# A change to a kernel

A Trainium2 kernel in raw Bass. Each change is traced through the code before it is run; then its result is given, and at the end why.

## The inputs

From the reference program:

~~~python
kernel_name = 'mk_decoder_postln_d2_seqx_r2_1117a1'
~~~

The reference program's inputs, by name, type and shape:

~~~text
x: float32 [8, 100, 512]
ctx_1024: float32 [8, 722, 512]
mask_BxS2_ik0: int32 [8, 722]
L0_attn_lmlg: float32 [512]
L0_attn_theta: float32 [512]
L0_attn_last_conv_init: float32 [512]
L0_xattn_Wq: float32 [512, 512]
L0_xattn_bq: float32 [512]
L0_xattn_Wk: float32 [512, 512]
L0_xattn_bk: float32 [512]
L0_xattn_Wv: float32 [512, 512]
L0_xattn_bv: float32 [512]
L0_xattn_Wo: float32 [512, 512]
L0_xattn_bo: float32 [512]
L0_ffn_U1: float32 [512, 128]
L0_ffn_V1: float32 [128, 2048]
L0_ffn_b1: float32 [2048]
L0_ffn_U2: float32 [2048, 128]
L0_ffn_V2: float32 [128, 512]
L0_ffn_b2: float32 [512]
L1_attn_Wq: float32 [512, 512]
L1_attn_Wk: float32 [512, 512]
L1_attn_Wv: float32 [512, 512]
L1_attn_Wo: float32 [512, 512]
L1_attn_gn_weight: float32 [512]
L1_attn_gn_bias: float32 [512]
L1_xattn_Wq: float32 [512, 512]
L1_xattn_Wkv: float32 [512, 1024]
L1_xattn_Wproj: float32 [512, 512]
L1_xattn_bproj: float32 [512]
L1_ffn_w1_w: float32 [2048, 512]
L1_ffn_w1_s: float32 [2048]
L1_ffn_w2_w: float32 [2048, 512]
L1_ffn_w2_s: float32 [2048]
L1_ffn_h1_w: float32 [2048, 2048]
L1_ffn_h1_s: float32 [2048]
L1_ffn_h2_w: float32 [2048, 2048]
L1_ffn_h2_s: float32 [2048]
L1_ffn_w3_w: float32 [512, 2048]
L1_ffn_w3_s: float32 [512]
~~~

## The kernel

This version passes the check below. Parts that the changes do not touch are left out, as marked.

~~~python
import concourse.bass as bass
from concourse import mybir
from contextlib import ExitStack
from collections import namedtuple
NB, T, D = 8, 100, 512
KEYS = 722
H, HD = 16, 32
P = 128
C = D // P
TOK = NB * T
HALF = TOK // 2
G = H // C
# ... lines 13 to 17 left out
KA = 512
HALVES = ((0, 362), (362, KEYS - 362))
PIECES = ((0, KA), (KA, KEYS - KA))
KC = 128
NKC = -(-KEYS // KC)
# ... lines 23 to 29 left out
for _n, _k in COLUMNS:
    COL_AT[_n] = sum(k for _, k in COLUMNS[:len(COL_AT)])
NCOL = sum(k for _, k in COLUMNS)
LN_CONV, LN_ATT0, LN_FFN0, LN_RET, LN_ATT1, LN_FFN1 = (NB * i for i in range(6))
BLOCKS = {}
_n = 0
for _name, _k in [("wk0", 2), ("wv0", 2), ("wq0", 2), ("wo0", 2), ("u1", 1), ("v1", 2), ("u2", 2), ("v2", 1),
                  ("rq", 2), ("rk", 2), ("rv", 2), ("ro", 2), ("wk1", 2), ("wv1", 2), ("wq1", 2), ("wo1", 2),
                  ("w12", M), ("h1", 2 * M), ("h2", 2 * M), ("w3", 2 * C)]:
    BLOCKS[_name] = _n
    _n += _k
Pair = namedtuple("Pair", "hi lo")
# ... lines 42 to 47 stand in the diff
R_UNITS = 4 * C
def key_rows(j):
    return min(KC, KEYS - j * KC)
def decoder_kernel(nc, d):
    fp32, f32r, i32 = mybir.dt.float32, mybir.dt.float32r, mybir.dt.int32
    ACT, ALU, AX = mybir.ActivationFunctionType, mybir.AluOpType, mybir.AxisListType
    top = [-(-nc.sbuf_base // 64) * 64]
    LIMIT = nc.sbuf_usable_end
    def at(name, shape, dt):
        n = 4
        for x in shape[1:]:
            n *= x
        t = nc.alloc_sbuf_tensor_at(name, shape, dt, offset=top[0])
        top[0] += -(-n // 32) * 32
        assert top[0] <= LIMIT, (name, top[0], LIMIT)
        return t
# ... lines 64 to 66 left out
    with ctx:
# ... lines 68 to 70 left out
        x_res = at("x_res", [T, NB, D], fp32)
        ident = at("ident", [P, P], fp32)
        cols = at("cols", [P, NCOL], fp32)
        y = at("y", [T, 2, D], fp32)
# ... lines 75 to 79 left out
        shared_end = top[0]
        xT = pair("xT", [P, C, TOK])
        resid = at("resid", [T, 2, D], fp32)
        rows = at("rows", [T, 3, D], fp32)
        sel = at("sel", [H, C, P], fp32)
        phase_at = top[0]
        wkv_at = top[0]
        wk, wv = pair("wk", [P, C, D]), pair("wv", [P, C, D])
        wqo_at = top[0]
        wqo = pair("wqo", [P, C, D])
        craw_at = top[0]
        ctx_raw = at("ctx_raw", [P, 2, KEYS], fp32)
        cT_at = top[0]
        cT = pair("cT", [P, C, KEYS])
        vv_at = top[0]
        vv = pair("vv", [P, NKC, D])
# ... lines 96 to 101 stand in the diff
        mask_raw = at("mask_raw", [T, KEYS], i32)
        rsum = at("rsum", [T, H], fp32)
        rinv = at("rinv", [T, P], fp32)
        nmax = at("nmax", [T, 2], fp32)
        pmax = at("pmax", [T, 2], fp32)
# ... lines 107 to 109 left out
        top[0] = shared_end
# ... lines 111 to 113 left out
        assert top[0] <= shared_end + 2 * 4 * C * TOK
        top[0] = conv_at
# ... lines 116 to 120 left out
        top[0] = shared_end
        acc = at("acc", [P, C, TOK], fp32)
        top[0] = wkv_at
        v1, u2 = pair("v1", [P, FF]), pair("u2", [P, M, RANK])
        assert top[0] <= wqo_at
        top[0] = cT_at
        u1, v2 = pair("u1", [P, C, RANK]), pair("v2", [P, D])
        f_p, f_q = pair("f_p", [P, TOK]), pair("f_q", [P, TOK])
        assert top[0] <= vv_at
        top[0] = vv_at
        f_act, f_g = at("f_act", [P, 4, HALF], fp32), pair("f_g", [P, 4, HALF])
        assert top[0] <= kT_at
        top[0] = wkv_at
        qk = [at("q_rope", [P, C, TOK], fp32), at("k_rope", [P, C, TOK], fp32)]
        kb, xb = pair("kb", [P, C, T]), pair("xb", [P, C, T])
        assert top[0] <= wqo_at
        top[0] = wqo_at
        rqo = pair("rqo", [P, C, D])
        assert top[0] <= craw_at
        ctab, stab = at("ctab", [P, T], fp32), at("stab", [P, T], fp32)
        rotm = at("rotm", [P, P], fp32)
        assert top[0] <= cT_at
        top[0] = cT_at
        qbd = pair("qbd", [P, C, G, T])
        vb = pair("vb", [T, D])
        r_o, r_oT = at("r_o", [P, C, T], fp32), pair("r_oT", [P, C, T])
        assert top[0] <= vv_at
        top[0] = vv_at
        decay = at("decay", [T, H, T], fp32)
        p_raw, pb = at("p_raw", [T, 2, G * T], fp32), pair("pb", [T, 2, G * T])
        gd, gsq = at("gd", [T, D], fp32), at("gsq", [T, D], fp32)
        gsum, gneg, gvar = (at(n, [T, H], fp32) for n in ("gsum", "gneg", "gvar"))
        gsum2, geps, groot = (at(n, [T, H], fp32) for n in ("gsum2", "geps", "groot"))
        assert top[0] <= kT_at
        top[0] = kT_at
        rk, rv = pair("rk", [P, C, D]), pair("rv", [P, C, D])
        cosx, sinx = at("cosx", [P, 2, HALF], fp32), at("sinx", [P, 2, HALF], fp32)
        top[0] = shared_end
# ... lines 159 to 164 left out
        psS = [ps("psS0", 2 * KA), ps("psS1", 2 * KA)]
        psT = ps("psT", 2 * KA)
        psO = ps("psO", KA)
        psJ = ps("psJ", KA)
        ln_bank = [psO[:, :], psJ[:, :]]
        bank4 = [t[:, i:i + KA] for i in (0, KA) for t in psS]
        tx_bank = bank4
        bank4b = [psT[:, 0:KA], psT[:, KA:2 * KA], psO[:, :], psJ[:, :]]
        consts_in, conv_in, x_in, small_ready = sem("consts_in"), sem("conv_in"), sem("x_in"), sem("small_ready")
        raw_in = [sem("raw_in0"), sem("raw_in1")]
        w_hi, w_split = sem("w_hi"), sem("w_split")
        dve_chain, act_chain = sem("dve_chain"), sem("act_chain")
        ln_in, ln_y, ln_stat, ln_mv = sem("ln_in"), sem("ln_y"), sem("ln_stat"), sem("ln_mv")
        ln_eps, ln_rstd, ln_x = sem("ln_eps"), sem("ln_rstd"), sem("ln_x")
        tx_mm, tx_hi, tx_lo = sem("tx_mm"), sem("tx_hi"), sem("tx_lo")
        conv_done = sem("conv_done")
        out_done = sem("out_done")
# ... lines 182 to 188 stand in the diff
        R = sems("ret_", "tables_in q_mm q_raw rot_mm cos sin rope zero kb_hi k_ready x_ready q_hi q_ready v_mm v_hi "
                         "v_lo s_mm decayed p_hi p_lo pv_mm g_sum g_mean g_dev g_sq g_sum2 g_eps g_root g_norm to_mm "
                         "o_affine o_hi o_lo")
        E = sems("ffn1_", "blk_used w_mm silu gated g_hi g_lo m_mm act conv_hi conv_lo")
        mx_raw, apart = sem("mx_raw"), sem("apart")
        def wait(eng, s, v):
            if isinstance(v, int) and v <= 0:
                return
            eng.wait_ge(s, v)
        def wait_apart(eng, s, v):
            wait(eng, s, v)
            if not isinstance(v, int):
                eng.sem_inc(apart, 1)
        def block_parts(name, i, w):
            n = BLOCKS[name] + i
            tall = w.hi.shape[1] if len(w.hi.shape) == 3 else 1
            wide = min(BLK, w.hi.shape[-1] * tall)
            src = raw[:, n % 2, 0:wide]
            if len(w.hi.shape) == 2:
                sl = slice(wide * i, wide * (i + 1))
                return w.hi[:, sl], w.lo[:, sl], src
            k = wide // w.hi.shape[-1]
            sl = slice(k * i, k * (i + 1))
            return w.hi[:, sl, :], w.lo[:, sl, :], src.rearrange("p (a b) -> p a b", a=k)
# ... lines 213 to 223 left out
        def _(sp):
            def blocks(name, k0, k):
                for i in range(k0, k0 + k):
                    n = BLOCKS[name] + i
                    wait(sp, w_split, n - 1)
                    sp.dma_start(raw[:, n % 2, :], d[name][i]).then_inc(raw_in[n % 2], 16)
            def context(a, b, cs):
                for c in cs:
# ... lines 232 to 237 stand in the diff
                    with nc.sync.Fori(1, NB) as b:
                        context(a, b, range(C))
                        sp.wait_ge(a.mask_done, b)
                        sp.dma_start(mask_raw[:, :], d["mask"][bass.ds(b, 1), :].broadcast_to([T, KEYS]))\
                          .then_inc(a.mask_in, 16)
                else:
                    with nc.sync.Fori(1, NB) as b:
                        context(a, b, range(C))
            sp.dma_start(cols[:, :], d["cols"]).then_inc(conv_in, 16)
            sp.dma_start(kvec[:, :, :], d["kvec"]).then_inc(conv_in, 16)
            blocks("wk0", 0, 2)
# ... lines 249 to 260 stand in the diff
            for n, k in (("u1", 1), ("v1", 2), ("u2", 2), ("v2", 1), ("rq", 2), ("rk", 2), ("rv", 2)):
                blocks(n, 0, k)
            sp.wait_ge(F.h_mm, 2 * M)
            sp.wait_ge(F.acc_mm, 2 * M)
            for t, n in ((ctab, "cos"), (stab, "sin"), (rotm, "rotm"), (decay, "decay")):
                sp.dma_start(t[:], d[n]).then_inc(R.tables_in, 16)
# ... lines 267 to 276 stand in the diff
                for e in range(2):
                    sp.wait_ge(w_split, 2 * i + (BLOCKS["w12"] + e - 1))
                    sp.dma_start(raw[:, e, :], d["ffn"][bass.ds(2 * i + e, 1)].rearrange("a p n -> (a p) n"))\
                      .then_inc(raw_in[e], 16)
            for b in range(NB):
                sp.wait_ge(ln_x, LN_LAST + b + 1)
                sp.dma_start(d["out"][b], x_res[:, b, :]).then_inc(out_done, 16)
            sp.wait_ge(out_done, 16 * NB)
        @block.gpsimd
        def _(pool):
            def split_lo(name, i, w):
                n = BLOCKS[name] + i
                hi, lo, src = block_parts(name, i, w)
                pool.wait_ge(w_hi, n + 1)
# ... lines 291 to 297 stand in the diff
                nc.gpsimd.tensor_tensor(qs.lo[:, :, :], q_all[:, :, bass.ds(b * T, T)], qs.hi[:, :, :], ALU.subtract)\
                  .then_inc(a.qs_done, 1)
            def mask_bias(a, b):
                wait_apart(pool, a.mask_in, 16 * (b + 1))
                wait_apart(pool, a.maxed, H * b)
                nc.gpsimd.tensor_scalar(maskb[:, :], mask_raw[:, :], 0.0, MASKED, ALU.is_equal, ALU.mult)\
                  .then_inc(a.mask_done, 1)
            def root(n, s):
                wait_apart(pool, ln_mv, n + 1)
                nc.gpsimd.tensor_scalar(veps[:, s, :], mv[:, s, 1:2], EPS, None, ALU.add).then_inc(ln_eps, 1)
                wait_apart(pool, ln_eps, n + 1)
                nc.gpsimd.tensor_tensor(rstd[:, s, :], veps[:, s, :], mhalf[0:T, 0:1], ALU.pow).then_inc(ln_rstd, 1)
            def add_bias(row, b, s, n, done):
                wait_apart(pool, ln_y, n - (0 if s is None else 1))
                s = s or 0
                nc.gpsimd.tensor_tensor(resid[:, s, :], x_res[:, b, :],
                                        rows[:, row, :], ALU.add).then_inc(done, 1)
            def attention(L, row, base):
                a = A[L]
                def batch(b, last, first=False):
                    if not first:
                        root(base + b - 1, 0)
                    if not last:
# ... lines 321 to 323 left out
                        if L == 1:
                            mask_bias(a, b + 1)
                    elif L == 0:
# ... lines 327 to 333 left out
                root(base + NB - 1, 0)
# ... lines 335 to 339 left out
            for i in range(2):
                split_lo("wv0", i, wv)
# ... lines 342 to 344 left out
            for b in range(NB):
                root(LN_CONV + b, b % 2)
            pool.wait_ge(conv_done, C * (NB + 1))
            nc.gpsimd.memset(p[:, :, KEYS:PK], 0.0).then_inc(A[0].pad_done, 1)
# ... lines 349 to 356 left out
            for b in range(NB):
                add_bias(1, b, b % 2, LN_FFN0 + b, ffn0_resid)
                root(LN_FFN0 + b, b % 2)
# ... lines 360 to 383 left out
            def keys_lo(b):
                wait_apart(pool, R.kb_hi, b + 1)
                nc.gpsimd.tensor_tensor(kb.lo[:, :, :], qk[1][:, :, bass.ds(b * T, T)], kb.hi[:, :, :], ALU.subtract)\
                  .then_inc(R.k_ready, 1)
            def retention_pool(b, front, back, norm2):
# ... lines 389 to 402 stand in the diff
            retention_pool(0, True, False, False)
            retention_pool(1, True, True, False)
            with nc.gpsimd.Fori(2, NB - 1) as b:
                retention_pool(b, True, True, True)
            retention_pool(NB - 1, True, True, True)
            retention_pool(NB, False, True, True)
            for i in range(2):
                split_lo("wk1", i, wk)
            retention_pool(NB + 1, False, False, True)
            for i in range(2):
                split_lo("wv1", i, wv)
            for i in range(2):
                split_lo("wq1", i, wqo)
            pool.wait_ge(ln_in, LN_RET + NB)
            mask_bias(A[1], 0)
            nc.gpsimd.memset(p[:, :, KEYS:PK], 0.0).then_inc(A[1].pad_done, 1)
# ... lines 419 to 423 left out
            def ffn_lo(i):
                for e in range(2):
                    wait_apart(pool, w_hi, 2 * i + (BLOCKS["w12"] + e + 1))
                    nc.gpsimd.tensor_tensor(fw.lo[:, e, :], raw[:, e, :], fw.hi[:, e, :], ALU.subtract)\
                      .then_inc(w_split, 1)
# ... lines 429 to 431 left out
            for b in range(NB):
                root(LN_FFN1 + b, b % 2)
        @block.scalar
        def _(act):
            def transposed_hi(n, b):
                act.wait_ge(tx_mm, n + 1)
                nc.scalar.activation(xT.hi[:, :, b * T:(b + 1) * T],
                                     tx_bank[n % 4][:, 0:C * T].rearrange("p (c t) -> p c t", c=C), ACT.Copy)\
                  .then_inc(tx_hi, 1)
            def weights_hi(name, i, w):
                n = BLOCKS[name] + i
                hi, _, src = block_parts(name, i, w)
# ... lines 444 to 453 stand in the diff
            def queries(a, bias):
                for i in range(2 * C):
                    m, h = i // 2, i % 2
                    act.wait_ge(a.q_mm, i + 1)
                    src = psS[i % 2][:, (i // 2 % 2) * KA:(i // 2 % 2) * KA + HALF]
                    dst = q_all[:, m, h * HALF:(h + 1) * HALF]
                    if bias:
                        nc.scalar.activation(dst, src, ACT.Identity, bias=att_bq[:, m:m + 1], scale=SCALE)\
                          .then_inc(a.q_done, 1)
                    else:
                        nc.scalar.activation(dst, src, ACT.Copy, scale=SCALE).then_inc(a.q_done, 1)
            def keys_hi(L, b, g, i):
                a = A[L]
                k0, kn = HALVES[i]
                act.wait_ge(a.k_mm, 8 * b + 2 * g + i + 1)
                dst = kT.hi[:, g % 2, k0:k0 + kn]
                if L == 0:
                    nc.scalar.activation(dst, psJ[:, 0:kn], ACT.Identity, bias=col("bk", g)).then_inc(a.k_hi, 1)
                else:
                    nc.scalar.activation(dst, psJ[:, 0:kn], ACT.Copy).then_inc(a.k_hi, 1)
            def values_hi(a, b, j):
                act.wait_ge(a.v_mm, NKC * b + j + 1)
# ... lines 476 to 478 left out
                nc.scalar.activation(vv.hi[0:n, j, :], psS[j % 2][0:n, 0:D], ACT.Copy).then_inc(a.v_hi, 1)
            def attention(L):
                a = A[L]
                def exps(b, h):
                    act.wait_ge(a.maxed, H * b + h + 1)
                    src = psS[h % 2][0:T, 0:KEYS] if L == 0 else p[:, h % 2, 0:KEYS]
                    nc.scalar.activation(p[:, h % 2, 0:KEYS], src, ACT.Exp, bias=nmax[:, h % 2:h % 2 + 1],
                                         accum_out=rsum[:, h:h + 1]).then_inc(a.exped, 1)
                def probs_hi(b, h):
# ... lines 488 to 491 left out
                    for i in range(2):
                        nc.scalar.activation(
                            pT.hi[:, pr % 2, HK * i:HK * i + HK, (h % 2) * T:(h % 2 + 1) * T],
                            psT[:, KA * i:KA * i + HK * T].rearrange("p (k t) -> p k t", k=HK), ACT.Copy)\
                          .then_inc(a.pt_hi, 1)
                def batch(b, last):
                    for t in range(H + 1):
# ... lines 499 to 503 left out
                        if i < 2 and g < C and t < 12:
                            keys_hi(L, b, g, i)
                        if t >= H - 1 and not last:
                            keys_hi(L, b + 1, 0, t - H + 1)
                        if 10 <= t < 10 + C and not last:
                            context_hi(a, b + 1, t - 10)
                        if L == 0 and last and 10 <= t < 10 + len(FFN0_BLOCKS):
                            if t == 10:
                                act.wait_ge(a.v_mm, NKC * NB)
                                act.wait_ge(a.k_mm, 2 * C * NB)
                            n, i = FFN0_BLOCKS[t - 10]
                            weights_hi(n, i, FFN0_W[n])
# ... lines 516 to 520 left out
                    nc.scalar.activation(rT[:, :], psT[0:H, 0:T], ACT.Copy).then_inc(a.rt_copied, 1)
# ... lines 522 to 524 left out
                    act.wait_ge(a.o_biased if L == 0 else a.o_scaled, b + 1)
                    nc.scalar.activation(oT.hi[:, :, :], oraw[:, :, :], ACT.Copy).then_inc(a.o_hi, 1)
# ... lines 527 to 529 left out
                if L == 0:
# ... lines 531 to 537 left out
            for i in range(2):
                weights_hi("wk0", i, wk)
# ... lines 540 to 546 left out
            for i in range(2):
                weights_hi("wv0", i, wv)
            for i in range(2):
                keys_hi(0, 0, 0, i)
            for i in range(2):
                weights_hi("wq0", i, wqo)
            for j in range(NKC):
                values_hi(A[0], 0, j)
            for b in range(NB):
                act.wait_ge(ln_in, LN_CONV + b + 1)
                wait(act, ln_x, LN_CONV + b - 1)
                nc.scalar.activation(y[:, b % 2, :], ln_bank[b % 2][0:T, :], ACT.Copy).then_inc(ln_y, 1)
# ... lines 559 to 561 left out
            nc.scalar.activation(att_bq[:, :], cols4("bq", C), ACT.Copy, scale=SCALE).then_inc(act_chain, 1)
            act.wait_ge(act_chain, 4)
            queries(A[0], True)
            act.wait_ge(A[0].q_done, 2 * C)
            queries_hi(A[0], 0)
            for i in range(2):
                weights_hi("wo0", i, wqo)
            attention(0)
            act.wait_ge(ln_in, LN_ATT0 + NB)
            for i in range(2):
                weights_hi("rq", i, rqo)
            for b in range(NB):
                transposed_hi(LN_ATT0 + b, b)
            for i in range(2):
                weights_hi("rk", i, rk)
            for h in range(2):
                act.wait_ge(F.p_mm, h + 1)
                nc.scalar.activation(f_p.hi[:, h * HALF:(h + 1) * HALF], bank4[2 * h][:, 0:HALF], ACT.Copy)\
                  .then_inc(F.p_hi, 1)
            for u in range(2 * M):
# ... lines 582 to 585 left out
                if u in (8, 16):
                    weights_hi("rv", u // 8 - 1, rv)
            for h in range(2):
                act.wait_ge(F.acc_mm, 2 * M - 1 + h)
                nc.scalar.activation(f_q.hi[:, h * HALF:(h + 1) * HALF], bank4[2 * h][:, 0:HALF], ACT.Copy)\
# ... lines 591 to 593 left out
            for u in range(R_UNITS):
                m, h = u // 2 % C, u % 2
                act.wait_ge(R.q_mm, u + 1)
                nc.scalar.activation(qk[u // (2 * C)][:, m, h * HALF:(h + 1) * HALF], bank4[u % 4][:, 0:HALF],
                                     ACT.Copy).then_inc(R.q_raw, 1)
            def operands_hi(b):
                ts = bass.ds(b * T, T)
                wait_apart(act, R.v_mm, b)
                nc.scalar.activation(xb.hi[:, :, :], xT.hi[:, :, ts], ACT.Copy)
                nc.scalar.activation(xb.lo[:, :, :], xT.lo[:, :, ts], ACT.Copy).then_inc(R.x_ready, 1)
                wait_apart(act, R.s_mm, C * b)
                for j in range(G):
                    r = slice(HD * j, HD * (j + 1))
                    last = nc.scalar.activation(qbd.hi[r, :, j, :], qk[0][r, :, ts], ACT.Copy)
                last.then_inc(R.q_hi, 1)
                nc.scalar.activation(kb.hi[:, :, :], qk[1][:, :, ts], ACT.Copy).then_inc(R.kb_hi, 1)
            def probs_hi(b, g):
                act.wait_ge(R.decayed, C * b + g + 1)
                wait(act, R.pv_mm, C * b + g - 1)
                nc.scalar.activation(pb.hi[:, g % 2, :], p_raw[:, g % 2, :], ACT.Copy).then_inc(R.p_hi, 1)
            def ffn_hi(i, e):
                act.wait_ge(raw_in[e], 16 * i + 16 * (BLOCKS["w12"] // 2 + 1))
                nc.scalar.activation(fw.hi[:, e, :], raw[:, e, :], ACT.Copy).then_inc(w_hi, 1)
            def retention_act(b, front, back):
                if front:
                    act.wait_ge(R.v_mm, b + 1)
                    wait(act, R.pv_mm, C * b)
                    nc.scalar.activation(vb.hi[:, :], psT[0:T, 0:D], ACT.Copy).then_inc(R.v_hi, 1)
                    for g in range(3):
                        probs_hi(b, g)
                    if not (isinstance(b, int) and b == NB - 1):
                        operands_hi(b + 1)
                    probs_hi(b, 3)
                if back:
                    act.wait_ge(R.to_mm, b)
                    wait(act, R.o_lo, b - 1)
                    for c in range(C):
                        last = nc.scalar.activation(r_o[:, c, :], psJ[:, c * T:(c + 1) * T], ACT.Identity,
                                                    bias=col("gnb", c), scale=col("gnw", c))
                    last.then_inc(R.o_affine, 1)
                    act.wait_ge(R.o_affine, b)
                    nc.scalar.activation(r_oT.hi[:, :, :], r_o[:, :, :], ACT.Copy).then_inc(R.o_hi, 1)
            act.wait_ge(R.rope, R_UNITS)
            act.wait_ge(R.zero, 2)
            operands_hi(0)
            for i in range(2):
                weights_hi("ro", i, rqo)
            retention_act(0, True, False)
# ... lines 642 to 659 stand in the diff
                values_hi(A[1], 0, j)
            queries(A[1], False)
            act.wait_ge(A[1].q_done, 2 * C)
            queries_hi(A[1], 0)
            for i in range(2):
                weights_hi("wo1", i, wqo)
# ... lines 666 to 682 left out
            for stage, (name, steps, func) in enumerate((("h1s", M, ACT.Gelu), ("h2s", M, ACT.Gelu),
                                                         ("w3s", C, ACT.Copy))):
                if stage:
                    act.wait_ge(E.m_mm, 2 * M * stage)
                    act.wait_ge(E.act, 2 * M * stage)
                    for k in range(M):
                        nc.scalar.activation(hid.hi[:, k, :], h_act[:, k, :], ACT.Copy).then_inc(E.conv_hi, 1)
# ... lines 690 to 710 left out
        def _(dve):
# ... lines 712 to 716 left out
            def norm_stats(n, s, src):
                nc.vector.bn_stats(stats[:, s, :], src).then_inc(ln_stat, 1)
                wait_apart(dve, ln_stat, n + 1)
                nc.vector.bn_aggr(mv[:, s, :], stats[:, s, :]).then_inc(ln_mv, 1)
            def norm_apply(n, s, src, b):
                dve.wait_ge(ln_rstd, n + 1)
                nc.vector.tensor_scalar(x_res[:, b, :], src,
                                        mv[:, s, 0:1], rstd[:, s, :], ALU.subtract, ALU.mult).then_inc(ln_x, 1)
            def transposed_lo(n, b):
                dve.wait_ge(tx_hi, n + 1)
                sl = slice(b * T, (b + 1) * T)
                nc.vector.tensor_tensor(xT.lo[:, :, sl],
                                        tx_bank[n % 4][:, 0:C * T].rearrange("p (c t) -> p c t", c=C),
                                        xT.hi[:, :, sl], ALU.subtract).then_inc(tx_lo, 1)
            def keys_lo(L, b, g, i):
                a = A[L]
                k0, kn = HALVES[i]
                dve.wait_ge(a.k_hi, 8 * b + 2 * g + i + 1)
                hi, lo = kT.hi[:, g % 2, k0:k0 + kn], kT.lo[:, g % 2, k0:k0 + kn]
                if L == 0:
                    nc.vector.scalar_tensor_tensor(lo, psJ[:, 0:kn], col("bk", g), hi, ALU.add, ALU.subtract)\
                      .then_inc(a.k_lo, 1)
                else:
                    nc.vector.tensor_tensor(lo, psJ[:, 0:kn], hi, ALU.subtract).then_inc(a.k_lo, 1)
            def values_lo(a, b, j):
                dve.wait_ge(a.v_hi, NKC * b + j + 1)
                n = key_rows(j)
                nc.vector.tensor_tensor(vv.lo[0:n, j, :], psS[j % 2][0:n, 0:D], vv.hi[0:n, j, :], ALU.subtract)\
                  .then_inc(a.v_lo, 1)
            def attention(L, base):
                a = A[L]
                def head_max(b, h):
                    wait_apart(dve, a.s_mm, H * b + h + 1)
                    m = nmax[:, h % 2:h % 2 + 1]
                    if L == 0:
                        nc.vector.tensor_reduce(m, psS[h % 2][0:T, 0:KEYS], AX.X, ALU.max, negate=True)\
                          .then_inc(a.maxed, 1)
                    else:
                        if h == 0:
                            wait_apart(dve, a.mask_done, b + 1)
                        nc.vector.tensor_tensor_reduce(out=p[:, h % 2, 0:KEYS], in0=psS[h % 2][0:T, 0:KEYS],
# ... lines 758 to 763 left out
                def probs_lo(b, h):
                    pr = h // 2
                    for i in range(2):
                        dve.wait_ge(a.pt_hi, 2 * (H * b + h) + i + 1)
                        sl = (slice(None), pr % 2, slice(HK * i, HK * i + HK), slice((h % 2) * T, (h % 2 + 1) * T))
                        nc.vector.tensor_tensor(pT.lo[sl],
                                                psT[:, KA * i:KA * i + HK * T].rearrange("p (k t) -> p k t", k=HK),
                                                pT.hi[sl], ALU.subtract).then_inc(a.pt_lo, 1)
# ... lines 772 to 780 left out
                def batch(b, last, first=False):
# ... lines 782 to 823 left out
                    dve.wait_ge(ln_in, base + b + 1)
# ... lines 825 to 833 left out
                norm_apply(base + NB - 1, 0, y[:, 0, :], NB - 1)
# ... lines 835 to 865 left out
            for k in range(1, NB):
# ... lines 867 to 870 left out
                if k in (4, 5):
                    keys_lo(0, 0, 0, k - 4)
# ... lines 873 to 880 left out
            for b in range(NB):
                dve.wait_ge(ln_y, LN_CONV + b + 1)
                norm_stats(LN_CONV + b, b % 2, y[:, b % 2, :])
                if b >= 1:
                    norm_apply(LN_CONV + b - 1, (b - 1) % 2, y[:, (b - 1) % 2, :], b - 1)
            norm_apply(LN_CONV + NB - 1, (NB - 1) % 2, y[:, (NB - 1) % 2, :], NB - 1)
# ... lines 887 to 891 left out
            def norm(n, b, s, src, other):
                dve.wait_ge(ln_in, n + 1)
                dve.wait_ge(ln_x, n - 1 if s is not None else n)
                s = s or 0
                nc.vector.tensor_tensor(y[:, s, :], src, other, ALU.add).then_inc(ln_y, 1)
                dve.wait_ge(ln_y, n + 1)
                norm_stats(n, s, y[:, s, :])
            def norms(base, bank, other, before, transposed=False):
                for b in range(NB):
                    before(b)
                    norm(base + b, b, b % 2, bank(b), other(b))
                    if b >= 1:
                        norm_apply(base + b - 1, (b - 1) % 2, y[:, (b - 1) % 2, :], b - 1)
                    if transposed and b >= 4:
                        transposed_lo(base + b - 4, b - 4)
                norm_apply(base + NB - 1, (NB - 1) % 2, y[:, (NB - 1) % 2, :], NB - 1)
# ... lines 908 to 910 left out
            for h in range(2):
                dve.wait_ge(F.p_hi, h + 1)
                sl = slice(h * HALF, (h + 1) * HALF)
                nc.vector.tensor_tensor(f_p.lo[:, sl], bank4[2 * h][:, 0:HALF], f_p.hi[:, sl], ALU.subtract)\
                  .then_inc(F.p_lo, 1)
            for u in range(2 * M):
# ... lines 917 to 920 left out
                nc.vector.tensor_tensor(f_g.lo[:, u % 4, :], f_act[:, u % 4, :], f_g.hi[:, u % 4, :], ALU.subtract)\
                  .then_inc(F.h_lo, 1)
            for h in range(2):
                dve.wait_ge(F.q_hi, h + 1)
                sl = slice(h * HALF, (h + 1) * HALF)
                nc.vector.tensor_tensor(f_q.lo[:, sl], bank4[2 * h][:, 0:HALF], f_q.hi[:, sl], ALU.subtract)\
# ... lines 927 to 937 left out
            def query_blocks_lo(b):
                ts = bass.ds(b * T, T)
                dve.wait_ge(R.q_hi, b + 1)
                for j in range(G):
                    r = slice(HD * j, HD * (j + 1))
                    last = nc.vector.tensor_tensor(qbd.lo[r, :, j, :], qk[0][r, :, ts], qbd.hi[r, :, j, :],
                                                   ALU.subtract)
# ... lines 945 to 950 stand in the diff
                    wait(dve, R.p_lo, C * b + g - 1)
                    nc.vector.tensor_tensor(p_raw[:, g % 2, :], bank4[g][0:T, 0:G * T],
                                            decay[:, G * g:G * (g + 1), :].rearrange("t h s -> t (h s)"), ALU.mult)\
                      .then_inc(R.decayed, 1)
                def p_lo(g):
                    dve.wait_ge(R.p_hi, C * b + g + 1)
                    nc.vector.tensor_tensor(pb.lo[:, g % 2, :], p_raw[:, g % 2, :], pb.hi[:, g % 2, :], ALU.subtract)\
                      .then_inc(R.p_lo, 1)
                if back:
                    dve.wait_ge(R.pv_mm, C * b)
                    nc.vector.tensor_reduce(gsum[:, :], heads(psO[0:T, 0:D]), AX.X, ALU.add).then_inc(R.g_sum, 1)
                    dve.wait_ge(R.g_sum, b)
                    nc.vector.tensor_scalar(gneg[:, :], gsum[:, :], -1.0 / HD, None, ALU.mult).then_inc(R.g_mean, 1)
# ... lines 964 to 980 stand in the diff
                if front:
                    decayed(2)
                    p_lo(1)
                if back:
# ... lines 985 to 990 stand in the diff
                    if not (isinstance(b, int) and b == NB - 1):
                        query_blocks_lo(b + 1)
                    p_lo(3)
                if back:
                    dve.wait_ge(R.o_hi, b)
                    nc.vector.tensor_tensor(r_oT.lo[:, :, :], r_o[:, :, :], r_oT.hi[:, :, :], ALU.subtract)\
                      .then_inc(R.o_lo, 1)
            query_blocks_lo(0)
            retention_dve(0, True, False, False)
            retention_dve(1, True, True, False)
            with nc.vector.Fori(2, NB - 1) as b:
# ... lines 1002 to 1016 stand in the diff
            for b in range(NB):
                transposed_lo(LN_ATT1 + b, b)
            def gate(i, q, first=False):
                dve.wait_ge(E.silu, 4 * i + q + 1)
# ... lines 1021 to 1025 left out
            def gate_parts(i, q):
# ... lines 1027 to 1030 left out
                nc.vector.tensor_tensor(hid.lo[sl], gated[:, q % 2, :], hid.hi[sl], ALU.subtract).then_inc(E.g_lo, 1)
# ... lines 1032 to 1038 left out
            for k in range(2 * M):
                dve.wait_ge(E.conv_hi, k + 1)
                nc.vector.tensor_tensor(hid.lo[:, k % M, :], h_act[:, k % M, :], hid.hi[:, k % M, :], ALU.subtract)\
                  .then_inc(E.conv_lo, 1)
            norms(LN_FFN1, lambda b: ln_bank[b % 2][0:T, :], lambda b: x_res[:, b, :], lambda b: None)
        @block.tensor
        def _(pe):
            def keys(a, b, g, i):
                k0, kn = HALVES[i]
                wait(pe, a.k_lo, 8 * b + 2 * g + i)
                for c in range(C):
                    sl = slice(P * g, P * (g + 1))
                    mm = three(psJ[:, 0:kn], (wk.hi[:, c, sl], wk.lo[:, c, sl]),
                               (cT.hi[:, c, k0:k0 + kn], cT.lo[:, c, k0:k0 + kn]), c == 0, c == C - 1)
                mm.then_inc(a.k_mm, 1)
            def values(a, b, j):
                if j < 2:
                    wait(pe, a.exped, H * b)
                else:
                    pe.wait_ge(a.v_lo, NKC * b + j - 1)
                n, k0 = key_rows(j), KC * j
                for c in range(C):
                    mm = three(psS[j % 2][0:n, 0:D], (cT.hi[:, c, k0:k0 + n], cT.lo[:, c, k0:k0 + n]),
                               (wv.hi[:, c, :], wv.lo[:, c, :]), c == 0, c == C - 1)
                mm.then_inc(a.v_mm, 1)
            def transpose_x(n, b):
                pe.wait_ge(ln_x, n + 1)
                wait(pe, tx_lo, n - 3)
                for c in range(C):
                    mm = nc.tensor.transpose(tx_bank[n % 4][:, c * T:(c + 1) * T], x_res[:, b, c * P:(c + 1) * P],
                                             ident[0:T, 0:T])
                mm.then_inc(tx_mm, 1)
            def queries(a, w):
                for i in range(2 * C):
                    m, h = i // 2, i % 2
                    wait(pe, a.q_done, i - 3)
                    out = psS[i % 2][:, (i // 2 % 2) * KA:(i // 2 % 2) * KA + HALF]
# ... lines 1076 to 1079 left out
                    mm.then_inc(a.q_mm, 1)
            def attention(L, base):
                a = A[L]
                def scores(b, h):
                    g, j = divmod(h, G)
                    if h == 0:
                        pe.wait_ge(a.qs_done, b + 1)
                    if j == 0:
                        pe.wait_ge(a.k_lo, 8 * b + 2 * g + 2)
                    if h < 2:
                        pe.wait_ge(a.v_lo, NKC * (b + 1))
# ... lines 1091 to 1097 left out
                def transposes(b, h):
# ... lines 1099 to 1102 left out
                    for k in range(NKC):
                        mm = nc.tensor.transpose(psT[:, KA * (k // HK) + T * (k % HK):KA * (k // HK) + T * (k % HK) + T],
# ... lines 1105 to 1117 left out
                def batch(b, last):
                    for t in range(H + 1):
# ... lines 1120 to 1126 left out
                        if i < 2 and g < C and t < 12:
                            keys(a, b, g, i)
                        if t >= H - 1 and not last:
                            if t == H - 1:
                                pe.wait_ge(a.ctx_split, C * (b + 2))
                            keys(a, b + 1, 0, t - H + 1)
# ... lines 1133 to 1139 left out
                    nc.tensor.transpose(psT[:, 0:T], rinv[:, :], ident[0:T, 0:T]).then_inc(a.rt_mm, 1)
# ... lines 1141 to 1149 left out
                    if isinstance(b, int) and b == 0:
                        pe.wait_ge(w_split, BLOCKS[("wo0", "wo1")[L]] + 2)
# ... lines 1152 to 1155 left out
                    mm.then_inc(ln_in, 1)
# ... lines 1157 to 1162 left out
            pe.wait_ge(w_split, 2)
            pe.wait_ge(A[0].ctx_split, C)
            for i in range(2):
                keys(A[0], 0, 0, i)
            pe.wait_ge(w_split, 4)
# ... lines 1168 to 1170 left out
            for b in range(NB):
# ... lines 1172 to 1174 left out
                if b == 1:
                    pe.wait_ge(A[0].k_lo, 2)
# ... lines 1177 to 1179 left out
                mm.then_inc(ln_in, 1)
            for b in range(NB):
                if b == 0:
                    pe.wait_ge(A[0].v_lo, NKC)
                transpose_x(LN_CONV + b, b)
            pe.wait_ge(tx_lo, NB)
            pe.wait_ge(w_split, BLOCKS["wq0"] + 2)
# ... lines 1187 to 1189 left out
            pe.wait_ge(w_split, BLOCKS["v2"] + 1)
# ... lines 1191 to 1211 left out
            for b in range(NB + 3):
                if b < NB:
                    wait(pe, ln_y, LN_FFN0 + b - 1)
                    tk = slice(b * T, (b + 1) * T)
                    three(ln_bank[b % 2][0:T, :], (f_q.hi[:, tk], f_q.lo[:, tk]), (v2.hi[:, :], v2.lo[:, :]),
                          True, True).then_inc(ln_in, 1)
# ... lines 1218 to 1220 left out
            pe.wait_ge(w_split, BLOCKS["rk"] + 2)
            pe.wait_ge(R.tables_in, 64)
            for u in range(R_UNITS + 1):
                if u < R_UNITS:
# ... lines 1225 to 1231 left out
                    mm.then_inc(R.q_mm, 1)
# ... lines 1233 to 1240 left out
            def retention_pe(b, front, back):
                if front:
                    pe.wait_ge(R.x_ready, b + 1)
                    wait(pe, R.v_lo, b)
                    for c in range(C):
                        mm = three(psT[0:T, 0:D], (xb.hi[:, c, :], xb.lo[:, c, :]), (rv.hi[:, c, :], rv.lo[:, c, :]),
                                   c == 0, c == C - 1)
                    mm.then_inc(R.v_mm, 1)
# ... lines 1249 to 1254 left out
                def weighted(g):
                    pe.wait_ge(R.p_lo, C * b + g + 1)
                    if g == 0:
                        wait(pe, R.g_dev, b)
                        pe.wait_ge(R.v_lo, b + 1)
# ... lines 1260 to 1264 left out
                if front:
                    weighted(0)
                    weighted(1)
                if back:
# ... lines 1269 to 1272 left out
                if front:
                    weighted(2)
                    weighted(3)
                if back:
                    pe.wait_ge(R.o_lo, b)
                    wait(pe, ln_y, LN_RET + b - 1)
                    for c in range(C):
                        mm = three(psT[0:T, KA:KA + D], (r_oT.hi[:, c, :], r_oT.lo[:, c, :]),
                                   (rqo.hi[:, c, :], rqo.lo[:, c, :]), c == 0, c == C - 1)
                    mm.then_inc(ln_in, 1)
            pe.wait_ge(R.sin, R_UNITS)
            pe.wait_ge(w_split, BLOCKS["rv"] + 2)
            retention_pe(0, True, False)
# ... lines 1286 to 1299 stand in the diff
            pe.wait_ge(A[1].v_lo, NKC)
            pe.wait_ge(w_split, BLOCKS["wq1"] + 2)
            queries(A[1], wqo)
            attention(1, LN_ATT1)
            pe.wait_ge(tx_lo, LN_ATT1 + NB)
            def gate_units(i):
                for e in range(2):
                    pe.wait_ge(w_split, 2 * i + (BLOCKS["w12"] + e + 1))
                    for h in range(2):
                        q, tk = 2 * e + h, slice(h * HALF, (h + 1) * HALF)
                        if not isinstance(i, int):
# ... lines 1311 to 1322 left out
            for stage, (name, steps) in enumerate((("h1", M // 2), ("h2", M // 2), ("w3", C // 2))):
                def step(i, stage=stage, name=name):
                    for o in range(2):
                        for e in range(2):
                            pe.wait_ge(w_split, 4 * i + (BLOCKS[name] + 2 * o + e + 1))
                            if e == 0 and (stage or not isinstance(i, int)):
# ... lines 1329 to 1346 left out
            for b in range(NB):
# ... lines 1348 to 1351 left out
                mm.then_inc(ln_in, 1)
def kernel(**inputs):
# ... lines 1354 to 1358 left out
    def halves(w):
        return np.ascontiguousarray(feats(w, D).reshape(P, 2, BLK).transpose(1, 0, 2))
# ... lines 1361 to 1367 left out
    x = f["x"].reshape(TOK, D)
    arrays = {}
    arrays["xT"] = np.ascontiguousarray(x.T.reshape(C, P, TOK).transpose(1, 0, 2))
    arrays["ctxT"] = np.ascontiguousarray(f["ctx_1024"].reshape(NB * KEYS, D).T.reshape(C, P, NB * KEYS))
# ... lines 1372 to 1380 left out
    arrays["wk1"], arrays["wv1"] = halves(f["L1_xattn_Wkv"][:, :D]), halves(f["L1_xattn_Wkv"][:, D:])
    for n, m in (("rq", "Wq"), ("rk", "Wk"), ("rv", "Wv"), ("ro", "Wo")):
        arrays[n] = halves(f["L1_attn_" + m].T)
    for n, m in (("bo", "L0_xattn_bo"), ("b2", "L0_ffn_b2"), ("bproj", "L1_xattn_bproj")):
        arrays[n] = f[m].reshape(1, D)
# ... lines 1386 to 1415 left out
    d["out"] = nc.dram_tensor("out_dram", (NB, T, D), mybir.dt.float32, kind="ExternalOutput").ap()
# ... lines 1417 to 1419 left out
~~~

## The check

Each version is built for the chip and then run in the instruction-level simulator with its race detector on. The run must end, and the outputs must be finite and agree with the reference within bounds. A version can fail by a data race, a semaphore race, a deadlock, NaN or inf, wrong values, a read of memory that it has not written, or a refusal by the build. The simulator fills memory that was never written with NaN and refuses most reads of bytes that still belong to an earlier tile. The race detector takes semaphore waits and drains, with what follows from them, as order. Queue order serves between TensorE's matmuls and transposes, except in the row-tile case below; on another engine it does not order a compute instruction's write after an earlier compute instruction's read, whatever the distance. It also counts as data races, when nothing orders them, two engines on one PSUM bank and 32-partition quadrant, reads included; two matmuls from different row tiles of one tiling mode into one bank and quadrant; and two Pool instructions in which different Q7 cores both read or both write the same 16 partitions, the cores being counted from each operand's start partition. A wait on an engine's compute instruction covers its earlier compute instructions. Most reads of SBUF or PSUM bytes last written under another tensor's name are refused, padding included.

## Change 1, to the kernel above

~~~diff
--- before.py
+++ after.py
@@ -42,6 +42,7 @@
 LN_LAST = LN_FFN1
 CH_DEC, CH_ANG = 7, 16
 MASKED = -1e38
+EARLY = NB - 2
 LOWEST = -3e38
 FFN_PAIRS = M // 2 + 2 * M + C
 FFN0_BLOCKS = [("u1", 0), ("v1", 0), ("v1", 1), ("u2", 0), ("u2", 1), ("v2", 0)]
@@ -96,6 +97,9 @@
         kT_at = top[0]
         kT = pair("kT", [P, 2, KEYS])
         conv_at = top[0]
+        top[0] = kT_at
+        ctx_more = at("ctx_more", [P, 2, KEYS], fp32)
+        top[0] = conv_at
         q_all = at("q_all", [P, C, TOK], fp32)
         p = at("p", [T, 2, PK], fp32)
         maskb = at("maskb", [T, KEYS], fp32)
@@ -182,7 +186,7 @@
         ffn0_resid = sem("ffn0_resid")
         def sems(prefix, names):
             return namedtuple("Sems", names)(*[sem(prefix + n) for n in names.split()])
-        A = [sems(f"att{L}_", "ctx_in0 ctx_in1 ctx_hi ctx_split k_mm k_hi k_lo v_mm v_hi v_lo q_mm q_done qs_hi qs_done "
+        A = [sems(f"att{L}_", "ctx_in0 ctx_in1 more_in ctx_hi ctx_split k_mm k_hi k_lo v_mm v_hi v_lo q_mm q_done qs_hi qs_done "
                               "s_mm maxed exped t_mm pt_hi pt_lo pv_mm o_copied rinv_done rt_mm rt_copied rb_mm "
                               "o_scaled o_biased o_hi o_lo resid_done mask_in mask_done pad_done") for L in range(2)]
         F = sems("ffn0_", "p_mm p_hi p_lo h_mm h_act h_hi h_lo acc_mm q_hi q_lo")
@@ -232,6 +236,9 @@
                     wait(sp, a.ctx_split, 4 * b + c - 1)
                     sp.dma_start(ctx_raw[:, c % 2, :], d["ctxT"][c, :, bass.ds(b * KEYS, KEYS)])\
                       .then_inc((a.ctx_in0, a.ctx_in1)[c % 2], 16)
+            def context_more(a):
+                for c in range(2, C):
+                    sp.dma_start(ctx_more[:, c % 2, :], d["ctxT"][c, :, 0:KEYS]).then_inc(a.more_in, 16)
             def attention_loads(L):
                 a = A[L]
                 if L == 1:
@@ -249,12 +256,12 @@
             context(A[0], 0, (0,))
             sp.dma_start(cin[:, :, :], d["xT"]).then_inc(x_in, 16)
             context(A[0], 0, (1,))
+            context_more(A[0])
             sp.dma_start(ident[:, :], d["ident"]).then_inc(consts_in, 16)
             sp.dma_start(sel[:, :, :], d["sel"]).then_inc(consts_in, 16)
             for i, n in enumerate(("bo", "b2", "bproj")):
                 sp.dma_start(rows[:, i, :], d[n][:, :].broadcast_to([T, D])).then_inc(consts_in, 16)
             blocks("wv0", 0, 2)
-            context(A[0], 0, (2, 3))
             blocks("wq0", 0, 2)
             blocks("wo0", 0, 2)
             attention_loads(0)
@@ -267,10 +274,10 @@
             blocks("ro", 0, 2)
             sp.wait_ge(R.rope, R_UNITS)
             context(A[1], 0, (0, 1))
+            context_more(A[1])
             sp.dma_start(mask_raw[:, :], d["mask"][0:1, :].broadcast_to([T, KEYS])).then_inc(A[1].mask_in, 16)
             for n in ("wk1", "wv1", "wq1"):
                 blocks(n, 0, 2)
-            context(A[1], 0, (2, 3))
             blocks("wo1", 0, 2)
             attention_loads(1)
             with nc.sync.Fori(0, FFN_PAIRS) as i:
@@ -291,7 +298,8 @@
                 nc.gpsimd.tensor_tensor(lo, src, hi, ALU.subtract).then_inc(w_split, 1)
             def context_lo(a, b, c):
                 wait_apart(pool, a.ctx_hi, 4 * b + c + 1)
-                nc.gpsimd.tensor_tensor(cT.lo[:, c, :], ctx_raw[:, c % 2, :], cT.hi[:, c, :], ALU.subtract)\
+                src = ctx_more if isinstance(b, int) and b == 0 and c >= 2 else ctx_raw
+                nc.gpsimd.tensor_tensor(cT.lo[:, c, :], src[:, c % 2, :], cT.hi[:, c, :], ALU.subtract)\
                   .then_inc(a.ctx_split, 1)
             def queries_lo(a, b):
                 wait_apart(pool, a.qs_hi, b + 1)
@@ -389,14 +397,14 @@
                 if back:
                     wait_apart(pool, R.g_dev, b)
                     nc.gpsimd.tensor_tensor(gsq[:, :], gd[:, :], gd[:, :], ALU.mult).then_inc(R.g_sq, 1)
-                if norm2:
-                    root(LN_RET + b - 2, 0)
                 if back:
                     wait_apart(pool, R.g_sum2, b)
                     nc.gpsimd.tensor_scalar(geps[:, :], gsum2[:, :], 1.0 / HD, EPS, ALU.mult, ALU.add)\
                       .then_inc(R.g_eps, 1)
                     wait_apart(pool, R.g_eps, b)
                     nc.gpsimd.tensor_tensor(groot[:, :], geps[:, :], mhalf[0:T, :], ALU.pow).then_inc(R.g_root, 1)
+                if norm2:
+                    root(LN_RET + b - 2, 0)
                 if front and not (isinstance(b, int) and b == NB - 1):
                     keys_lo(b + 1)
             keys_lo(0)
@@ -444,10 +452,17 @@
                 act.wait_ge(raw_in[n % 2], 16 * (n // 2 + 1))
                 nc.scalar.activation(hi, src, ACT.Copy).then_inc(w_hi, 1)
             def context_hi(a, b, c):
-                act.wait_ge((a.ctx_in0, a.ctx_in1)[c % 2], 16 * (2 * b + c // 2 + 1))
+                src = ctx_raw
+                if not isinstance(b, int) or b:
+                    act.wait_ge((a.ctx_in0, a.ctx_in1)[c % 2], 16 * (2 * b + c // 2))
+                elif c < 2:
+                    act.wait_ge((a.ctx_in0, a.ctx_in1)[c], 16)
+                else:
+                    act.wait_ge(a.more_in, 32)
+                    src = ctx_more
                 if c == 0:
                     wait(act, a.k_mm, 2 * C * b)
-                nc.scalar.activation(cT.hi[:, c, :], ctx_raw[:, c % 2, :], ACT.Copy).then_inc(a.ctx_hi, 1)
+                nc.scalar.activation(cT.hi[:, c, :], src[:, c % 2, :], ACT.Copy).then_inc(a.ctx_hi, 1)
             def queries_hi(a, b):
                 wait_apart(act, a.s_mm, H * b)
                 nc.scalar.activation(qs.hi[:, :, :], q_all[:, :, bass.ds(b * T, T)], ACT.Copy).then_inc(a.qs_hi, 1)
@@ -642,18 +657,19 @@
             with nc.scalar.Fori(1, NB - 1) as b:
                 retention_act(b, True, True)
             retention_act(NB - 1, True, True)
+            for b in range(EARLY):
+                transposed_hi(LN_RET + b, b)
             for i in range(2):
                 weights_hi("wk1", i, wk)
-            retention_act(NB, False, True)
-            for i in range(2):
-                weights_hi("wv1", i, wv)
-            act.wait_ge(ln_in, LN_RET + NB)
             for c in range(C):
                 context_hi(A[1], 0, c)
-            for b in range(NB):
+            retention_act(NB, False, True)
+            for i in range(2):
+                weights_hi("wv1", i, wv)
+            for i in range(2):
+                keys_hi(1, 0, 0, i)
+            for b in range(EARLY, NB):
                 transposed_hi(LN_RET + b, b)
-            for i in range(2):
-                keys_hi(1, 0, 0, i)
             for i in range(2):
                 weights_hi("wq1", i, wqo)
             for j in range(NKC):
@@ -945,6 +961,10 @@
                 last.then_inc(R.q_ready, 1)
             heads = lambda t: t.rearrange("t (h e) -> t h e", h=H)
             spread = lambda t: t[:, :].unsqueeze(2).to_broadcast([T, H, HD])
+            def first_context_lo(c):
+                dve.wait_ge(A[1].ctx_hi, c + 1)
+                nc.vector.tensor_tensor(cT.lo[:, c, :], (ctx_more if c >= 2 else ctx_raw)[:, c % 2, :], cT.hi[:, c, :],
+                                        ALU.subtract).then_inc(A[1].ctx_split, 1)
             def retention_dve(b, front, back, norm2):
                 def decayed(g):
                     dve.wait_ge(R.s_mm, C * b + g + 1)
@@ -964,17 +984,14 @@
                     dve.wait_ge(R.g_mean, b)
                     nc.vector.tensor_tensor(heads(gd[:, :]), heads(psO[0:T, 0:D]), spread(gneg), ALU.add)\
                       .then_inc(R.g_dev, 1)
-                if norm2:
-                    norm(LN_RET + b - 2, b - 2, None, psT[0:T, KA:KA + D], x_res[:, b - 2, :])
                 if front:
                     dve.wait_ge(R.v_hi, b + 1)
                     nc.vector.tensor_tensor(vb.lo[:, :], psT[0:T, 0:D], vb.hi[:, :], ALU.subtract).then_inc(R.v_lo, 1)
                     decayed(0)
                     decayed(1)
-                if front:
                     p_lo(0)
                 if norm2:
-                    norm_apply(LN_RET + b - 2, 0, y[:, 0, :], b - 2)
+                    norm(LN_RET + b - 2, b - 2, None, psT[0:T, KA:KA + D], x_res[:, b - 2, :])
                 if back:
                     dve.wait_ge(R.g_sq, b)
                     nc.vector.tensor_reduce(gsum2[:, :], heads(gsq[:, :]), AX.X, ALU.add).then_inc(R.g_sum2, 1)
@@ -985,6 +1002,12 @@
                     dve.wait_ge(R.g_root, b)
                     nc.vector.tensor_tensor(heads(gd[:, :]), heads(gd[:, :]), spread(groot), ALU.mult)\
                       .then_inc(R.g_norm, 1)
+                if norm2:
+                    norm_apply(LN_RET + b - 2, 0, y[:, 0, :], b - 2)
+                if back and not front:
+                    for n in range(EARLY):
+                        transposed_lo(LN_RET + n, n)
+                    first_context_lo(0)
                 if front:
                     decayed(3)
                     p_lo(2)
@@ -1002,15 +1025,14 @@
                 retention_dve(b, True, True, True)
             retention_dve(NB - 1, True, True, True)
             retention_dve(NB, False, True, True)
+            dve.wait_ge(ln_in, LN_RET + NB)
+            for c in range(1, C):
+                first_context_lo(c)
             retention_dve(NB + 1, False, False, True)
-            for c in range(C):
-                dve.wait_ge(A[1].ctx_hi, c + 1)
-                nc.vector.tensor_tensor(cT.lo[:, c, :], ctx_raw[:, c % 2, :], cT.hi[:, c, :], ALU.subtract)\
-                  .then_inc(A[1].ctx_split, 1)
-            for b in range(NB):
+            for i in range(2):
+                keys_lo(1, 0, 0, i)
+            for b in range(EARLY, NB):
                 transposed_lo(LN_RET + b, b)
-            for i in range(2):
-                keys_lo(1, 0, 0, i)
             for j in range(NKC):
                 values_lo(A[1], 0, j)
             attention(1, LN_ATT1)
@@ -1286,14 +1308,16 @@
             pe.wait_ge(w_split, BLOCKS["ro"] + 2)
             with nc.tensor.Fori(1, NB) as b:
                 retention_pe(b, True, True)
+            for b in range(EARLY):
+                transpose_x(LN_RET + b, b)
             retention_pe(NB, False, True)
-            for b in range(NB):
+            pe.wait_ge(w_split, BLOCKS["wk1"] + 2)
+            pe.wait_ge(A[1].ctx_split, C)
+            for i in range(2):
+                keys(A[1], 0, 0, i)
+            for b in range(EARLY, NB):
                 transpose_x(LN_RET + b, b)
             pe.wait_ge(tx_lo, LN_RET + NB)
-            pe.wait_ge(w_split, BLOCKS["wk1"] + 2)
-            pe.wait_ge(A[1].ctx_split, C)
-            for i in range(2):
-                keys(A[1], 0, 0, i)
             pe.wait_ge(w_split, BLOCKS["wv1"] + 2)
             for j in range(NKC):
                 values(A[1], 0, j)
~~~

### Trace

1. Diff in order.
 - New `EARLY = 6`. New `ctx_more` [P, 2, KEYS] at `kT_at`. New semaphore `more_in` per layer.
 - SP: `context_more` loads chunks 2 and 3 of batch 0 in both layers; `context(.., 0, (2, 3))` goes.
 - Pool: `context_lo` picks its source; `root` moves behind `groot`.
 - Act: new counts in `context_hi`; six early `transposed_hi`; `context_hi(A[1], 0, c)` moves ahead of `retention_act(NB, ...)`; the `ln_in` wait goes; `keys_hi` moves up.
 - DVE: `first_context_lo`; `norm` and `norm_apply` move; `transposed_lo` is split 6 + 2.
 - PE: six early `transpose_x`; `keys` before the last two.

2. Bytes of `ctx_more`. 2·722·4 = 5776 bytes at `kT_at`, exactly `kT.hi`; `top[0]` is restored to `conv_at`, so no space is added. In layer 1 the same bytes are the start of `rk.hi` (8192 bytes). Could the DMA overwrite live `rk`? SP first runs `sp.wait_ge(R.rope, R_UNITS)`; the printed sequence puts the rope results after the raw and rotated products, and PE's `q_mm` units are the readers of `rk`. The position is that of the existing `ctx_raw` load, which overlays `rotm` and the tables. `rv` starts at +16384 and is not touched.

3. Does `keys_hi` overwrite `ctx_more` before it is read? In both layers PE waits `ctx_split` ≥ 4 before `keys`, and `keys_hi` waits `k_mm`. Each split follows `ctx_hi`, so Act's reads and the split engine's reads are all behind that chain. Reads of `kT` come only after writes under its own name.

4. Counts of the context loads. Batch 0 now gives each of `ctx_in0`, `ctx_in1` 16. Batch 1, c=0: 16·(2+0)=32, the second load; c=2: 48, the third. Batch 7, c=3: 16·15=240 = 16 + 7·32. `more_in` gets two DMAs and is waited at 32, the full sum, so no partial completion satisfies it. Batch 1's DMA into `ctx_raw` slot 0 waits `ctx_split` ≥ 3, slot 1 waits 4; both readers are done. As the Trainium skill's DMA page warns, two DMAs in flight on one semaphore could mix; here the earlier `ctx_in` load was already waited for through the split.

5. Layer 1 overlay at `cT_at`. `cT.hi` is 0..11552, `cT.lo` 11552..23104. `qbd.hi` 0..6400, `qbd.lo` ..12800, `vb.hi` ..14848, `vb.lo` ..16896, `r_o` ..18496, `r_oT.hi` ..20096, `r_oT.lo` ..21696. Act now writes `cT.hi` without the removed `ln_in` wait. Only `qbd` lies there. Its last readers are the batch 7 scores; Act's `probs_hi(7, 3)` waited `decayed` ≥ 32, and each `decayed` waited `s_mm`. Closed for every chunk.

6. `first_context_lo(0)` writes 11552..14440: `qbd.lo` and `vb.hi`. DVE waited `pv_mm` ≥ 32 at the head of `retention_dve(8)`; PE had waited `v_lo`, so DVE's own read of `vb.hi` is also covered. The batch 8 `r_o` and `r_oT` start at 16896, above it. Chunks 1..3 write 14440..23104, including `r_oT`; they follow `dve.wait_ge(ln_in, 32)`, which PE raises after reading `r_oT` and after waiting `o_lo` ≥ 8. Closed.

7. Early transposes, banks. n = 24..29 use `bank4[0..3, 0, 1]`. Last readers there are DVE's `decayed` of batch 7; PE's `weighted(3)` waited `p_lo` ≥ 32, issued after all four. For b=4 PE waits `tx_lo` ≥ 25, b=5 waits 26, so reused banks are drained by Act and DVE. Banks `psJ` and `psT`, used next by `retention_pe(8)`, are different.

8. Is early writing of `xT` safe against Act's own `operands_hi` reads? Act's queue would not order it for the detector. PE waited `x_ready` ≥ 8 before its transposes, and Act waits `tx_mm` ≥ 25; the chain closes. DVE's `xT.lo` write waits `tx_hi`, after that.

9. Deadlock at the early transposes. `ln_x` must reach 30: `retention_dve(7)` applies n = 29. PE at b=4 needs DVE inside `retention_dve(8)`. That needs `pv_mm` 32 (given), `ln_in` ≥ 31 for `norm(30)` (given by `retention_pe(7)`), `g_sq`, `g_root`, `ln_rstd` 31 from Pool (only DVE feeds these). Then `transposed_lo` 24 needs Act's `tx_hi` 25, reachable. `first_context_lo(0)` needs `ctx_hi` 1, after `weights_hi("wk1")`, whose blocks wait only on the `ro` splits. PE meanwhile reaches `to_mm`. No cycle.

10. Moved `norm` and `root`, middle trip b=4. DVE: means, `v_lo`, `decayed(0)`, `decayed(1)`, `p_lo(0)`, `norm(26)`, wait `g_sq`, sum, wait `g_root`, `g_norm`, `norm_apply(26)` on `ln_rstd` ≥ 27. Pool: gsq, wait `g_sum2`, geps, groot, then root. Every signal precedes its wait. PE's output matmul into `psT[KA:]` waits `ln_y` ≥ 27, which is `norm(26)`'s add. Reuse of `y` slot 0, `stats`, `mv` is held by `ln_x` ≥ n; reuse of `veps` and `geps` by `ln_mv` and `g_sum2`, each behind DVE's wait on the preceding Pool result.

11. Tail. DVE: chunks 1..3, `retention_dve(9)`, `keys_lo` twice, `transposed_lo` 30, 31. PE: keys i=0, i=1 (needs `k_lo` ≥ 1), transposes 30 and 31 with `ln_x` 31, 32. Act: `retention_act(8)`, wv1, `keys_hi` twice, `transposed_hi`. Pool: `retention_pool(8)`, wk1, `retention_pool(9)`, wv1. `norm(31)` needs `ln_in` 32, given before PE's keys. The orders agree. `psJ` is free for keys since PE waited `o_lo` ≥ 8, behind Act's `o_affine` reads. `psS` is free for `values` after `tx_lo` ≥ 32.

12. The removed `ln_in` wait also guarded `weights_hi("wq1")` over `rqo`. Act now reaches it after `k_mm` ≥ 1 and `tx_mm` ≥ 32, both issued by PE after the last `rqo` matmul; matmuls complete in program order per the Trainium skill's TensorE page. Closed.

13. Layer 0: the Act and Pool call sites of `context_hi` and `context_lo` are left out. SP loses waits and gains none, so nothing printed turns circular. `ctx_split` is raised by DVE for batch 0 and Pool afterwards in layer 1; Act's `k_mm` ≥ 8 wait separates them.

14. Weighing: no fault was found. The riskiest new access is Act's early `cT.hi` write over `qbd`, closed by `act.wait_ge(R.decayed, C * b + g + 1)` in `probs_hi(7, 3)`. Forecast: a pass, with the left-out lines as the remaining doubt.

Verdict before the run: it passes the check (chance of passing: 87 in 100).

### Result

The version passed the check.

## Why change 1 passed

A near version deadlocked:

~~~text
DeadlockException: Deadlock detected!
simulate(): machine quiescent with 53 timeline(s) still parked — deadlock:
  core 0 I-1887: parked on SemWait { wait: SyncWait { sync_type: semaphore, id: 163, ant_name: Some("att1_k_mm"), wait_mode: sem_ge_imm, wait_value: Some(2), wait_reg: None }, receive_overhead_ns: 8 }
  core 0 I-285: parked on SemWait { wait: SyncWait { sync_type: semaphore, id: 107, ant_name: Some("w_split"), wait_mode: sem_ge_imm, wait_value: Some(27), wait_reg: None }, receive_overhead_ns: 0 }
[cut]
~~~

From that version to this one:

~~~diff
--- before.py
+++ after.py
@@ -1030,8 +1030,8 @@
                 first_context_lo(c)
             retention_dve(NB + 1, False, False, True)
+            for i in range(2):
+                keys_lo(1, 0, 0, i)
             for b in range(EARLY, NB):
                 transposed_lo(LN_RET + b, b)
-            for i in range(2):
-                keys_lo(1, 0, 0, i)
             for j in range(NKC):
                 values_lo(A[1], 0, j)
~~~

The place most easily broken is the tail of layer 1's hand-over, where three engines now do the first keys before the last two transposes. PE runs `keys(A[1], 0, 0, i)` for i = 0, 1 and only then `transpose_x` for n = 30, 31. Act runs `keys_hi` twice and then `transposed_hi`. DVE must follow the same order, and does: `keys_lo(1, 0, 0, i)` stands before `for b in range(EARLY, NB)`.

In the near version DVE ran `transposed_lo(30)` first. It waits for `tx_hi` 31, which Act raises only after both `keys_hi`. Act's second waits for `k_mm` 2, and the message shows exactly that: `att1_k_mm`, value 2. PE gives the second `k_mm` only after `wait(pe, a.k_lo, 8 * b + 2 * g + i)`, value 1 at i = 1, which DVE had not reached. That closes the circle.

The other printed wait, `w_split` 27, is likely SP's for block 28, the first of `wo1`; it needs a `wq1` split that the parked Act never fed, so it is a consequence. The PE and DVE waits are not printed and come from the code. The deciding rule also comes from the code: each engine's stream runs in order, and one `psJ` bank with its `k_lo` wait serialises the two halves.

On a chip. No chip run of this version is shown, and a pass in the simulator leaves that open.

The trace in hindsight. Step 11 decided it: it set out the tail order of DVE, PE, Act and Pool, gave the `k_lo` ≥ 1 wait of the second keys, and found that the orders agree. It did not follow what the opposite order on DVE would do, yet the facts it lists are the ones needed.

Steps 2 and 13 rested partly on left-out lines: the readers of `rk` before `R.rope`, and the layer 0 call sites of `context_hi` and `context_lo`. The pass settles both for the simulator, along with the overlays of steps 5 and 6.

To carry over. When work is moved ahead of other work on several engines that hand one bank back and forth, write each engine's new order side by side and check that the second half's wait is fed before any engine parks on the later work.
